# A change to a kernel

A Trainium2 kernel in raw Bass. Each change is traced through the code before it is run; then its result is given, and at the end why.

## The inputs

From the reference program:

~~~python
kernel_name = 'mk_flamingo_gated_d2_seqx_r8_d89b05'
~~~

The reference program's inputs, by name, type and shape:

~~~text
x: float32 [16, 64, 256]
ctx_2048: float32 [16, 64, 256]
mask_BxS2_ik0: int32 [16, 64]
g_xattn: float32 [2]
g_ffn: float32 [2]
L0_xattn_Wq: float32 [256, 256]
L0_xattn_bq: float32 [256]
L0_xattn_Wk: float32 [256, 256]
L0_xattn_bk: float32 [256]
L0_xattn_Wv: float32 [256, 256]
L0_xattn_bv: float32 [256]
L0_xattn_Wo: float32 [256, 256]
L0_xattn_bo: float32 [256]
L0_xattn_ln_gamma: float32 [256]
L0_xattn_ln_beta: float32 [256]
L0_xattn_residual_scale: float32 []
L0_ffn_rw1: float32 [256, 128]
L0_ffn_rw2: float32 [128, 8]
L0_ffn_w1: float32 [8, 256, 1024]
L0_ffn_b1: float32 [8, 1024]
L0_ffn_w2: float32 [8, 1024, 256]
L0_ffn_b2: float32 [8, 256]
L1_ffn_gate_weight: float32 [64, 256]
L1_ffn_inv_mapping: int32 [8, 8]
L1_ffn_mask_up_W: float32 [8, 256, 8]
L1_ffn_gate_W: float32 [8, 176, 256]
L1_ffn_gate_qa: float32 [8, 8, 8, 256]
L1_ffn_gate_qb: float32 [8, 8, 176, 8]
L1_ffn_gate_scale: float32 [8, 176]
L1_ffn_up_W: float32 [8, 176, 256]
L1_ffn_up_qa: float32 [8, 8, 8, 256]
L1_ffn_up_qb: float32 [8, 8, 176, 8]
L1_ffn_up_scale: float32 [8, 176]
L1_ffn_down_W: float32 [8, 256, 176]
L1_ffn_down_qa: float32 [8, 8, 8, 176]
L1_ffn_down_qb: float32 [8, 8, 256, 8]
L1_ffn_down_scale: float32 [8, 256]
L1_ffn_sh_gate_W: float32 [352, 256]
L1_ffn_sh_up_W: float32 [352, 256]
L1_ffn_sh_down_W: float32 [256, 352]
~~~

## The kernel

This version passes the check below. Parts that the changes do not touch are left out, as marked.

~~~python
from contextlib import ExitStack
import concourse.bass as bass
from concourse import mybir
ALU = mybir.AluOpType
ACT = mybir.ActivationFunctionType
AX = mybir.AxisListType
F32 = mybir.dt.float32
F32R = mybir.dt.float32r
I32 = mybir.dt.int32
ds = bass.ds
P = 128
B, S, D = 16, 64, 256
T = B * S
NT = T // P
KT = D // P
NH, HD = 16, 16
HT = P // HD
HP = NH // 2
# ... lines 19 to 25 left out
NSLOT, CAP, ST = 15, 255, 256
NS = 2
KR = K1 * R1
CH = 512
NCH = T // CH
TC = CH // P
# ... lines 32 to 35 left out
CLIP = 50.0
QSCALE = 1.0 / float(HD) ** 0.5
RES_MAX = 0.3
WX, WL, WD, WA, WN = 0, 1024, 1408, 1920, 2176
SD, SN = 3 * P * KT, 3 * P * KT + 2 * D
UB = 64
# ... lines 42 to 47 stand in the diff
    def __call__(self, instruction):
        instruction.then_inc(self.sem, 1)
        self.n += 1
    def wait(self):
        self.engine.wait_ge(self.sem, self.base + self.n)
def apart(engine, turns):
    engine.sem_inc(turns, 1)
def each(ap, n):
    p, a = ap.shape
    return ap.unsqueeze(2).broadcast_to([p, a, n])
def rows(ap, n):
    p, a = ap.shape
    return ap.unsqueeze(1).broadcast_to([p, n, a])
def build(nc, x_in, ctxT_in, ctxTt_in, ctx2_in, mask_in, gx_in, gf_in, wq_in, wk_in, wv_in, wo_in, bqk_in,
          rows_in, rs_in, rw1_in, rw2_in, w1_in, b1_in, w2_in, b2_in, gw_in, inv_in, mu_in, wf_in, sc_in,
          ws_in, out):
    with ExitStack() as ctx:
        psum = [ctx.enter_context(nc.psum_tensor(f"bank{i}", [P, 512], F32)) for i in range(8)]
        def buf(name, shape, dt=F32, where=ctx):
            return where.enter_context(nc.sbuf_tensor(name, shape, dt))
# ... lines 68 to 71 left out
        hmask = buf("hmask", [P, HT])
# ... lines 73 to 100 left out
        yg = nc.dram_tensor("moe_out", (CAP * NSLOT + 1, D), F32).ap()
        cg = nc.dram_tensor("moe_const", (NSLOT, D), F32).ap()
        xg_zero, routing_ready = sem("xg_zero"), sem("routing_ready")
# ... lines 104 to 121 stand in the diff
            rows_ready, turned = sem("norm_rows_ready"), sem("norm_turned")
            def __init__(self, hn, norms, turns):
                self.hn, self.halves, self.tiles = hn, 2 * norms, NT * turns
# ... lines 125 to 127 left out
            def statistics(self, dve, v, scale2=None, src=None, before=None, stats_done=False):
                src = x if src is None else src
                for half in range(2):
                    tiles = slice(half * NT // 2, (half + 1) * NT // 2)
# ... lines 132 to 139 left out
                    if scale2 is None:
                        nc.vector.tensor_scalar(var[:, tiles], mv[:, tiles, 1], EPS, None, ALU.add
                                                ).then_inc(self.var_ready, 1)
                    else:
                        nc.vector.tensor_scalar(var[:, tiles], mv[:, tiles, 1], scale2, EPS, ALU.mult,
                                                ALU.add).then_inc(self.var_ready, 1)
            def power(self, pool):
                for half in range(2):
                    tiles = slice(half * NT // 2, (half + 1) * NT // 2)
# ... lines 149 to 158 left out
            def transpose(self, pe):
                for t in range(NT):
                    pe.wait_ge(self.rows_ready, self.tiles + t + 1)
                    for k in range(KT):
                        at = k * 2 * P + (t % 2) * P
                        last = nc.tensor.transpose(psum[t // 2][:, at:at + P], self.hn[:, t, k * P:(k + 1) * P],
                                                   ident[:, :])
                    last.then_inc(self.turned, 1)
            def turned_bank(self, engine, j):
                engine.wait_ge(self.turned, self.tiles + 2 * j + 2)
                return psum[j][:, :].rearrange("p (k t) -> p k t", k=KT)
        s46 = ExitStack()
        far = buf("far", [P, S], F32, s46)
        lo_b = buf("lo_b", [P, S], F32, s46)
# ... lines 173 to 188 left out
        with ExitStack() as s1:
            def buf1(name, shape, dt=F32):
                return buf(name, shape, dt, s1)
            kT = buf1("kT", [P, KT, T])
            qT = buf1("qT", [P, KT, T])
            oT = buf1("oT", [P, KT, T])
            wo = buf1("wo", [P, KT, D])
            wv = buf1("wv", [P, KT, D])
            lrow = buf1("lrow", [P, 4, D])
# ... lines 198 to 204 stand in the diff
            ld = {n: sem(f"ld_{n}") for n in ("wk", "wqk", "rest", "small", "mask")}
            ld_x, ld_ctx = [sem(f"ld_x{h}") for h in range(2)], [sem(f"ld_ctx{h}") for h in range(2)]
# ... lines 207 to 210 left out
            with ExitStack() as s1a:
                ctxT = buf("ctxT", [P, KT, T], F32, s1a)
# ... lines 213 to 220 left out
                with nc.Block() as block:
                    @block.sync
                    def _(sp):
# ... lines 224 to 235 left out
                        for h in range(2):
                            sp.dma_start(mraw[h * S:(h + 1) * S, :], mask_in).then_inc(ld["mask"], 16)
# ... lines 238 to 240 left out
                        sp.dma_start(xg.rearrange("(p r) d -> p r d", p=P), rows(zrow[:, :], NSLOT * ST // P)
# ... lines 242 to 244 left out
                    def _(pool):
# ... lines 246 to 250 left out
                        g(nc.gpsimd.memset(hmask[:, :], 1.0))
# ... lines 252 to 254 left out
                                                ).then_inc(const_ready, 1)
                        g(nc.gpsimd.affine_select(out=hmask[:, :], in_=hmask[:, :], compare_op=ALU.is_ge, fill=0.0,
                                                  base=0, pattern=[[-HD, HT]], channel_multiplier=1))
# ... lines 258 to 263 stand in the diff
                            pool.wait_ge(vx_zero, h + 1)
                            nc.gpsimd.memset(vx[h * S:(h + 1) * S, :, :, h * VC + HD:h * VC + HD + 1], 1.0
                                             ).then_inc(vx_zero, 1)
                        pool.wait_ge(vx_zero, 3)
# ... lines 268 to 274 stand in the diff
                        n1.statistics(dve, v, before=lambda half: dve.wait_ge(ld_x[half], 16))
                        dve.wait_ge(ld["mask"], 32)
                        v(nc.vector.tensor_copy(mflt[:, :], mraw[:, :]))
# ... lines 278 to 282 left out
                        v(nc.vector.tensor_scalar(mcol[:, 1, :], mcol[:, 0, :], -1.0, CLIP, ALU.add, ALU.mult))
# ... lines 284 to 286 left out
                    def _(pe):
                        pe.wait_ge(ld["wk"], 16)
                        for c in range(NCH):
                            pe.wait_ge(ld_ctx[c], 16)
                            for m in range(KT):
                                for k in range(KT):
                                    last = nc.tensor.matmul(psum[4 + m * NCH + c][:, :], wk[:, k, m * P:(m + 1) * P],
                                                            ctxT[:, k, c * CH:(c + 1) * CH], start=(k == 0),
# ... lines 295 to 300 left out
                        for m in range(KT):
                            for c in range(NCH):
                                for k in range(KT):
                                    last = nc.tensor.matmul(psum[m * NCH + c][:, :], wq[:, k, m * P:(m + 1) * P],
                                                            hT[:, k, c * CH:(c + 1) * CH], start=(k == 0),
# ... lines 306 to 308 left out
                    def _(act):
                        a = Steps(act, act_step)
                        for c in range(NCH):
                            cols = slice(c * CH, (c + 1) * CH)
                            act.dma_start(ctxT[:, :, cols], ctxT_in.rearrange("(k p) t -> p k t", p=P)[:, :, cols]
# ... lines 314 to 321 left out
                        for c in range(NCH):
                            for m in range(KT):
                                act.wait_ge(k_done, c * KT + m + 1)
                                a(nc.scalar.activation(kT[:, m, c * CH:(c + 1) * CH], psum[4 + m * NCH + c][:, :],
# ... lines 326 to 329 left out
                        for m in range(KT):
                            for c in range(NCH):
                                act.wait_ge(q_done, m * NCH + c + 1)
                                nc.scalar.activation(qT[:, m, c * CH:(c + 1) * CH], psum[m * NCH + c][:, :],
                                                     ACT.Identity, bias=bqk[:, 0, m:m + 1], scale=QSCALE)
            with ExitStack() as s2:
                cv = buf("cv", [P, XR, KT, P], F32, s2)
                sc = buf("sc", [P, XC, CH], F32, s2)
                pt = buf("pt", [P, XC, CH], F32, s2)
                rc = buf("rc", [P, XR, NH], F32, s2)
                o = buf("o", [P, XR, NH, HD], F32, s2)
                cv_in = [sem(f"cv_in{j}") for j in range(XR)]
                v_done, vx_ready, s_done, sc_ready = sem("v_done"), sem("vx_ready"), sem("s_done"), sem("sc_ready")
                p_ready, pv_done, rc_ready, o_ready = sem("p_ready"), sem("pv_done"), sem("rc_ready"), sem("o_ready")
                o_turned, o_copied = sem("o_turned"), sem("o_copied")
                NI = B // XC
                with nc.Block() as block:
                    @block.sync
                    def _(sp):
                        with sp.Fori(0, NI) as it:
                            for j in range(XR):
                                sp.wait_ge(v_done, XR * it + j + 1)
                                sp.dma_start(cv[:, j, :, :],
                                             ctxTt_in[ds(XR * it + j, 1)].rearrange("o (k p) c -> p (o k) c", p=P)
                                             ).then_inc(cv_in[j], 16)
                    @block.gpsimd
                    def _(pool):
# ... lines 357 to 363 stand in the diff
                        pe.sem_inc(s_done, XC)
                        def values(tile):
                            n, s = tile
                            pe.wait_ge(o_copied, n + 1)
                            pe.wait_ge(cv_in[s], 16 * ((n - s) // XR) + 16 if isinstance(n, int)
                                       else (n - s) * (16 // XR) + 16)
                            for k in range(KT):
                                last = nc.tensor.matmul(psum[s][:, 0:D], cv[:, s, k, :], wv[:, k, :],
                                                        start=(k == 0), stop=(k == KT - 1))
# ... lines 373 to 388 stand in the diff
                            pe.wait_ge(o_ready, n + 1)
                            pe.wait_ge(vx_ready, 2 * (2 * n + 2))
                            pe.wait_ge(p_ready, 2 * n + 2 + XC)
                            for hp in range(HP):
                                for h in range(2):
                                    j = 2 * s + h
                                    last = nc.tensor.matmul(psum[6 + s][h * S:(h + 1) * S, hp * 2 * VC:(hp + 1) * 2 * VC],
                                                            pt[:, j, hp * S:(hp + 1) * S], vx[:, j, hp, :],
                                                            start=True, stop=True)
                                    if hp == HP - 1:
                                        last.then_inc(pv_done, 1)
                        def turn(tile):
                            n, s = tile
                            pe.wait_ge(o_ready, n + 1 + XR)
                            for k in range(KT):
                                last = nc.tensor.transpose(psum[s][:, k * P:(k + 1) * P],
                                                           o[:, s, k * HT:(k + 1) * HT, :].rearrange(
                                                               "p h d -> p (h d)"), ident[:, :])
                            last.then_inc(o_turned, 1)
                        def step(tile, nxt, _):
# ... lines 409 to 411 left out
                            if nxt is not None:
                                values(nxt)
                            pe.wait_ge(vx_ready, 4 * (tile[0] + 1))
# ... lines 415 to 424 stand in the diff
                            dve.wait_ge(v_done, n + 1 + XR)
                            dve.wait_ge(pv_done, 2 * n + 2)
                            for g in range(2):
                                bank = psum[s][:, 0:D].rearrange("p (q h d) -> p q h d", h=2, d=HD)
                                own = slice(g * S, (g + 1) * S)
                                for h in range(2):
                                    nc.vector.tensor_tensor(
                                        vx[h * S:(h + 1) * S, 2 * s + g, :, h * VC:h * VC + HD], bank[own, :, h, :],
                                        lrow[own, 0, :].rearrange("p (q h d) -> p q h d", h=2, d=HD)[:, :, h, :],
# ... lines 434 to 443 stand in the diff
                            dve.wait_ge(pv_done, 2 * n + 2 + XC)
                            dve.wait_ge(o_ready, n + 1)
                            heads = psum[6 + s][:, 0:HP * 2 * VC].rearrange("p (h c) -> p h c", c=VC)
# ... lines 447 to 449 left out
                            nc.vector.tensor_tensor(o[:, s, :, :], heads[:, :, 0:HD], each(rc[:, s, :], HD),
                                                    ALU.mult).then_inc(o_ready, 1)
                        def step(tile, nxt, _):
# ... lines 453 to 459 left out
                        over_tiles(dve, step)
                    @block.scalar
                    def _(act):
                        nc.scalar.preload_act_table(ACT.Exp)
                        act.sem_inc(p_ready, XC)
                        act.sem_inc(pv_done, XC)
                        act.sem_inc(o_turned, XR)
                        act.sem_inc(o_copied, XR)
                        def exponentials(tile):
# ... lines 469 to 475 stand in the diff
                                                     scale=mcol[:, 0, ds(b, 1)]).then_inc(p_ready, 1)
                        def step(tile, nxt, _):
# ... lines 478 to 480 left out
                            act.wait_ge(o_turned, n + 1 + XR)
                            apart(act, turns)
                            nc.scalar.activation(oT[:, :, ds(n * P, P)],
# ... lines 484 to 486 left out
                        over_tiles(act, step)
            with ExitStack() as s3:
# ... lines 489 to 499 left out
                with nc.Block() as block:
# ... lines 501 to 505 left out
                    def _(pool):
# ... lines 507 to 518 left out
                        for n, part in enumerate((order[:, 0:E0, :], order[:, E0:, :])):
                            nc.gpsimd.affine_select(out=part, in_=part, compare_op=ALU.is_ge, fill=0.0, base=n - 1,
# ... lines 521 to 525 left out
                    def _(pe):
# ... lines 527 to 535 left out
                        for c in range(NCH):
                            for k in range(KT):
                                last = nc.tensor.matmul(psum[4 + c][:, :], rw1[:, k, :], hT[:, k, c * CH:(c + 1) * CH],
# ... lines 539 to 587 left out
        with ExitStack() as s4:
# ... lines 589 to 611 left out
            with nc.Block() as block:
                @block.sync
                def _(sp):
# ... lines 615 to 621 left out
                    for i in range(NSLOT):
# ... lines 623 to 636 left out
                        sp.dma_start(b1s[:, i % 4, :], b1_in[:, ds(e * C0, C0)]).then_inc(b1_sem[i % 4], 16)
# ... lines 638 to 647 left out
                def _(pool):
                    for n, part in enumerate((xhi, xlo)):
                        nc.gpsimd.memset(part[:, :, :, ST - 1:ST].bitcast(F32), 0.0).then_inc(col_zero, 1)
# ... lines 651 to 654 left out
                    for h in range(2):
                        for bound, fill in ((far, -FAR), (lo_b, MASKED)):
                            part = bound[h * S:(h + 1) * S, :]
# ... lines 658 to 667 left out
                def _(pe):
# ... lines 669 to 678 left out
                    def turn(i):
# ... lines 680 to 683 left out
                        for t in range(2):
                            for k in range(KT):
                                at = k * ST + t * P
# ... lines 687 to 689 left out
                    def hidden(i):
# ... lines 691 to 695 left out
                        for m in range(C0):
# ... lines 697 to 700 left out
                            for k in range(KT):
                                at = k * I0 + m * P
# ... lines 703 to 708 left out
                    def output(i):
# ... lines 710 to 713 left out
                        for t in range(2):
                            n = 0
                            for m in range(C0):
                                if t == 0 and m % 2 == 0:
                                    pe.wait_ge(split_ready, 4 * i + m // 2 + 1)
                                at = 2048 + m * D
# ... lines 720 to 784 left out
                def _(dve):
# ... lines 786 to 813 left out
                    def position():
                        v(nc.vector.tensor_tensor(runs[:, 0, 4:, :], oh[:, 0, :, :], oh[:, 1, :, :], ALU.add))
                        v.wait()
                        for n, back in enumerate((1, 2, 4)):
                            step = nc.vector.tensor_tensor(runs[:, n + 1, 4:, :], runs[:, n, 4:, :],
                                                           runs[:, n, 4 - back:4 + NT - back, :], ALU.add)
                            v(step) if n < 2 else step.then_inc(runs_ready, 1)
                            v.wait()
                        for k in range(2):
                            nc.vector.tensor_reduce(cnt[:, k, :], oh[:, k, :, :].rearrange("p t e -> p e t"), AX.X,
                                                    ALU.add).then_inc(cnt_ready, 1)
# ... lines 825 to 895 left out
                    def split(i):
                        s = i % 2
                        for b in range(4):
                            dve.wait_ge(hi_ready, 4 * i + b + 1)
                            part = slice(2 * b, 2 * b + 2)
                            nc.vector.tensor_tensor(hlo[:, s, part, :].rearrange("p m t -> p (m t)"), ga[:, b, :],
                                                    hhi[:, s, part, :].rearrange("p m t -> p (m t)").bitcast(F32),
# ... lines 903 to 917 left out
        with ExitStack() as s5:
            hn = buf("hn5", [P, NT, D], F32, s5)
            ctxT = buf("ctxT5", [P, KT, T], F32, s5)
            qT = buf("qT5", [P, KT, T], F32, s5)
# ... lines 922 to 924 left out
            far_r = buf("far_r", [P, S], F32R, s5)
            ident_r = buf("ident_r", [P, P], F32R, s5)
            kx = buf("kx6", [P, XC, KT, HT, S], F32, s5)
            kx_ready = sem("kx6_ready")
# ... lines 929 to 933 left out
            with nc.Block() as block:
                @block.sync
                def _(sp):
                    sp.dma_start(ctxT[:, :, :], ctxT_in.rearrange("(k p) t -> p k t", p=P)).then_inc(ld5, 16)
# ... lines 938 to 943 left out
                def _(pool):
# ... lines 945 to 951 left out
                                ap=pos[:, k, t:t + 1], axis=0)).then_inc(yk_in[t // 2], 16)
                    for j in range(NT // 2):
                        pool.wait_ge(yk_in[j], 64)
# ... lines 955 to 961 stand in the diff
                        last = nc.tensor.transpose(psum[t // TC][0:2 * E0, (t % TC) * P:(t % TC + 1) * P],
                                                   wts[:, t, :, :].rearrange("p j e -> p (j e)"), ident[:, :])
                        if t % TC == TC - 1:
# ... lines 965 to 975 left out
                def _(dve):
                    v = dve_steps
                    dve.wait_ge(ce_in, 16)
                    nc.vector.tensor_tensor(cst[0:E0, :], cst[0:E0, :], ceg[:, :], ALU.add).then_inc(cst_ready, 1)
                    for j in range(NT // 2):
                        dve.wait_ge(add_done, 2 * j + 2)
                        v(nc.vector.tensor_tensor(x[:, 2 * j:2 * j + 2, :], x[:, 2 * j:2 * j + 2, :],
                                                  psum[4 + j][:, :].rearrange("p (t d) -> p t d", t=2), ALU.add))
                    v.wait()
                    def add(half):
                        tiles = range(half * NT // 2, (half + 1) * NT // 2)
                        for k in range(2):
                            for t in tiles:
                                dve.wait_ge(yk_in[t // 2], 64)
                                v(nc.vector.scalar_tensor_tensor(x[:, t, :], yk[:, k, t, :], t1[:, 6 + k, t:t + 1],
                                                                 x[:, t, :], ALU.mult, ALU.add))
                            v.wait()
                    n5.statistics(dve, v, before=add)
                    n5.normalise(dve)
                @block.scalar
                def _(act):
                    nc.scalar.activation(ident_r[:, :], ident[:, :], ACT.Copy)
                    for c in range(NCH):
                        act.wait_ge(w_turned, c + 1)
                        nc.scalar.activation(watT[:, c * CH:(c + 1) * CH], psum[c][0:2 * E0, :], ACT.Copy
                                             ).then_inc(w_copied, 1)
                    nc.scalar.activation(far_r[:, :], far[:, :], ACT.Copy)
                    for j in range(4):
                        nc.scalar.activation(qT[:, :, 2 * P * j:2 * P * (j + 1)], n5.turned_bank(act, j), ACT.Copy,
# ... lines 1005 to 1010 left out
            with ExitStack() as s6:
                qs = buf("qs6", [P, XC, KT, S], F32, s6)
                cv = buf("cv6", [P, XC, D], F32, s6)
                vx = buf("vx6", [P, XC, HP, 2 * VC], F32, s6)
                sm = buf("sm6", [P, XR, KT, HT, S], F32, s6)
                mx = buf("mx6", [P, XR, KT, HT], F32, s6)
                pt = buf("pt6", [P, XR, HP, P], F32, s6)
                rc = buf("rc6", [P, XR, NH], F32, s6)
                o = buf("o6", [P, XR, NH, HD], F32, s6)
                cv_in = [sem(f"cv6_in{j}") for j in range(XC)]
                vx_zero, qs_ready, vx_ready = sem("vx6_zero"), sem("qs6_ready"), sem("vx6_ready")
                s_done, s_read, e_ready = sem("s6_done"), sem("s6_read"), sem("e6_ready")
                p_turned, pt_ready, pv_done, o_added = sem("p6_turned"), sem("pt6_ready"), sem("pv6_done"), sem("o6_added")
                mask_step, out_step = sem("mask_step"), sem("out_step")
                NI = B // XC
                with nc.Block() as block:
                    @block.sync
                    def _(sp):
                        with sp.Fori(0, NI) as it:
                            for j in range(XC):
                                sp.wait_ge(vx_ready, 2 * (XC * it + j + 1))
                                src = ctx2_in[ds(XC * it + j, 1)].rearrange("o s d -> (o s) d")
                                for h in range(2):
                                    sp.dma_start(cv[h * S:(h + 1) * S, j, :], src).then_inc(cv_in[j], 16)
# ... lines 1035 to 1045 stand in the diff
                                                    whi[:, h, WN:WN + SN].bitcast(F32), ALU.subtract
                                                    ).then_inc(ws_ready, 1)
                    @block.tensor
                    def _(pe):
                        pe.sem_inc(s_done, XC)
                        pe.sem_inc(pv_done, XC)
                        def scores(tile, k):
                            n, s = tile
                            if k == 0:
                                pe.wait_ge(kx_ready, KT * (2 * n + 2))
                                pe.wait_ge(qs_ready, 2 * n + 2)
                            pe.wait_ge(s_read, KT * n + k + 1)
                            nc.tensor.matmul(psum[KT * s + k][:, :], ident_r[:, :], rows(far_r[:, :], HT),
                                             start=True, stop=False)
                            for h in range(2):
                                last = nc.tensor.matmul(psum[KT * s + k][h * S:(h + 1) * S, :],
                                                        qs[:, 2 * s + h, k, :],
                                                        kx[:, 2 * s + h, k, :, :].rearrange("p h s -> p (h s)"),
                                                        start=False, stop=True)
                            last.then_inc(s_done, 1)
                        def step(tile, nxt, _):
# ... lines 1067 to 1069 left out
                            for k in range(KT):
                                pe.wait_ge(e_ready, KT * n + k + 1 + KT * XR)
                                pe.wait_ge(pt_ready, KT * n + k + 1)
                                for q in range(HP // KT):
# ... lines 1074 to 1082 left out
                            pe.wait_ge(vx_ready, 2 * (2 * n + 2) + 2 * XC)
                            for hp in range(HP):
                                for h in range(2):
                                    last = nc.tensor.matmul(
                                        psum[6 + s][h * S:(h + 1) * S, hp * 2 * VC:(hp + 1) * 2 * VC],
                                        pt[:, s, hp, h * S:(h + 1) * S], vx[:, 2 * s + h, hp, :],
                                        start=True, stop=True)
                                    if hp == HP - 1:
# ... lines 1091 to 1093 left out
                        over_tiles(pe, step)
                    @block.vector
                    def _(dve):
                        dve.sem_inc(s_read, KT * XR)
                        dve.sem_inc(o_added, XR)
# ... lines 1099 to 1101 left out
                        for h in range(2):
                            v(nc.vector.memset(vx[h * S:(h + 1) * S, :, :, h * VC + HD:h * VC + HD + 1], 1.0))
                        def masked(tile):
# ... lines 1105 to 1107 left out
                            for k in range(KT):
                                dve.wait_ge(s_done, 2 * n + k + 1 + XC)
                                bank = psum[KT * s + k][:, :].rearrange("p (h s) -> p h s", s=S)
                                part = sm[:, s, k, :, :]
                                nc.vector.tensor_tensor(part, bank, rows(lo_b[:, :], HT), ALU.max
                                                        ).then_inc(s_read, 1)
                                dve.wait_ge(s_read, KT * n + k + 1 + KT * XR)
# ... lines 1115 to 1117 left out
                        def step(tile, nxt, _):
# ... lines 1119 to 1122 left out
                            dve.wait_ge(pv_done, 2 * n + 2 + XC)
                            dve.wait_ge(o_added, n + XR)
# ... lines 1125 to 1131 left out
                            nc.vector.tensor_tensor(rows_x, rows_x, o[:, s, :, :].rearrange("p h d -> p (h d)"),
                                                    ALU.add).then_inc(o_added, 1)
# ... lines 1134 to 1136 left out
                    def _(act):
                        act.sem_inc(e_ready, KT * XR)
                        act.sem_inc(pt_ready, KT)
                        act.sem_inc(p_turned, KT * XR)
                        act.sem_inc(vx_ready, 2 * XC)
                        def queries(tile):
                            n, s = tile
                            for h in range(2):
                                j = 2 * s + h
                                act.wait_ge(s_done, 2 * n + 2)
# ... lines 1147 to 1149 left out
                        def values(tile):
                            n, s = tile
                            for g in range(2):
                                j = 2 * s + g
                                act.wait_ge(cv_in[j], 32 * ((n - s) // XR) + 32 if isinstance(n, int)
# ... lines 1155 to 1162 left out
                        def exponentials(tile):
                            n, s = tile
                            for k in range(KT):
                                act.wait_ge(mask_step, 2 * (KT * n + k) + 2)
                                part = sm[:, s, k, :, :]
                                nc.scalar.activation(part, part, ACT.Exp).then_inc(e_ready, 1)
                        def step(tile, nxt, after):
                            n, s = tile
                            for k in range(KT):
                                act.wait_ge(p_turned, KT * n + k + 1 + KT * XR)
# ... lines 1173 to 1190 left out
        with ExitStack() as s7:
# ... lines 1192 to 1208 left out
            def load_group(sp, g):
                sp.dma_start(raw[:, 0:WN], wf_in[ds(g, 1)].rearrange("o p c -> (o p) c")).then_inc(w_loaded, 16)
# ... lines 1211 to 1215 left out
            def scale(pool, g):
# ... lines 1217 to 1221 left out
                nc.gpsimd.tensor_tensor(dn, dn, scb[S:P, 3 * P:NSC], ALU.mult).then_inc(scaled_ready, 1)
# ... lines 1223 to 1237 left out
            def low_part(pool, g, s, part):
                a, b = WPARTS[part]
                pool.wait_ge(wh_ready, 2 * g + part + 1)
# ... lines 1241 to 1246 left out
            with ExitStack() as s7a:
# ... lines 1248 to 1273 left out
                with nc.Block() as block:
# ... lines 1275 to 1280 left out
                    def _(pool):
# ... lines 1282 to 1291 left out
                        pool.sem_inc(iota_ready, 1)
# ... lines 1293 to 1353 left out
                with nc.Block() as block:
# ... lines 1355 to 1367 left out
                    def _(pe):
# ... lines 1369 to 1372 left out
                        def hidden(q):
# ... lines 1374 to 1378 left out
                            for j in range(3):
                                ops = []
                                for k in range(KT):
                                    at = WN + (k * 3 + j) * P
# ... lines 1383 to 1385 left out
                        def down(q):
                            h = q // NCH
                            pe.wait_ge(s_lo, 2 * q + 2)
                            for t in range(TC):
# ... lines 1390 to 1393 left out
                                for m, r in enumerate(UNITS):
                                    at = WN + SD + m * D
# ... lines 1396 to 1398 left out
                        def by_place(c):
# ... lines 1400 to 1405 left out
                            for t in range(TC):
                                at = (c * TC + t) * P
# ... lines 1408 to 1573 left out
            with ExitStack() as s8:
# ... lines 1575 to 1596 left out
                def wait(engine, name, value):
                    if not isinstance(value, int) or value > 0:
                        engine.wait_ge(q8[name], value)
                def item_of(g, s, c):
                    return dict(g=g, s=s, c=c, n=g * NCH + c)
                def pair(it, first=False, last=False):
# ... lines 1603 to 1617 left out
                with nc.Block() as block:
# ... lines 1619 to 1645 left out
                    def _(pe):
# ... lines 1647 to 1668 left out
                        def body(prev, i, nxt):
# ... lines 1670 to 1702 left out
                            if i is not None:
                                wait(pe, "walo_ready", n + 1)
                                for f, (w, a) in enumerate(((wlo, wahi), (whi, walo), (whi, wahi))):
                                    for j in range(2):
                                        r, at = slice(j * KR, (j + 1) * KR), WL + j * P
# ... lines 1708 to 1731 left out
                    def _(dve):
# ... lines 1733 to 1754 left out
                        def body(prev, i, nxt):
                            if i is not None:
                                n, c = i["n"], i["c"]
                                wait(dve, "qa_done", n + 1)
                                wait(dve, "we_ready", n + 1)
                                nc.vector.tensor_tensor(waf, psum[2][:, :], we[:, c, :], ALU.mult
                                                        ).then_inc(q8["waf_ready"], 1)
                                wait(dve, "wahi_ready", n + 1)
                                nc.vector.tensor_tensor(walo[:, :], waf, wahi[:, :].bitcast(F32), ALU.subtract
                                                        ).then_inc(q8["walo_ready"], 1)
                            if nxt is not None:
                                mix(nxt)
                            if prev is not None:
                                m, cp = prev["n"], prev["c"]
                                wait(dve, "dq_done", m + 1)
                                nc.vector.tensor_tensor(h1f[UB:P, :], psum[7][UB:P, :], we[UB:P, cp, :], ALU.mult
                                                        ).then_inc(q8["wadf_ready"], 1)
                                wait(dve, "wadhi_ready", m + 1)
                                nc.vector.tensor_tensor(h1lo[UB:P, cp, :], h1f[UB:P, :],
                                                        h1hi[UB:P, cp, :].bitcast(F32), ALU.subtract
                                                        ).then_inc(q8["wadlo_ready"], 1)
                            if i is not None:
                                n, c = i["n"], i["c"]
                                wait(dve, "dn_done", TC * (n - 1))
                                wait(dve, "t_done", 3 * n + 2)
                                wait(dve, "sg_ready", 2 * n + 1)
                                wait(dve, "hlo_ready", 2 * n)
                                nc.vector.tensor_tensor(h0f, sg0, psum[5][:, :], ALU.mult
                                                        ).then_inc(q8["hf_ready"], 1)
                            if prev is not None:
                                accumulate(prev, [0])
                            if i is not None:
                                wait(dve, "t_done", 3 * n + 3)
                                wait(dve, "sg_ready", 2 * n + 2)
                                nc.vector.tensor_tensor(h1f[0:IB, :], sg1[:, :], psum[6][UB:UB + IB, :], ALU.mult
                                                        ).then_inc(q8["hf_ready"], 1)
                            if prev is not None:
                                accumulate(prev, range(1, TC))
                            if i is not None:
                                wait(dve, "hhi_ready", 2 * n + 1)
                                nc.vector.tensor_tensor(h0lo[:, c, :], h0f, h0hi[:, c, :].bitcast(F32),
                                                        ALU.subtract).then_inc(q8["hlo_ready"], 1)
                                wait(dve, "hhi_ready", 2 * n + 2)
                                nc.vector.tensor_tensor(h1lo[0:IB, c, :], h1f[0:IB, :],
                                                        h1hi[0:IB, c, :].bitcast(F32), ALU.subtract
                                                        ).then_inc(q8["hlo_ready"], 1)
# ... lines 1801 to 1804 left out
                    def _(act):
# ... lines 1806 to 1820 left out
                        def body(prev, i, nxt):
                            if i is not None:
                                n, c = i["n"], i["c"]
                                wait(act, "we_done", n + 1)
                                wait(act, "wadf_ready", n - 1)
                                nc.scalar.activation(we[:, c, :], psum[3][:, :], ACT.Copy).then_inc(q8["we_ready"], 1)
                                wait(act, "waf_ready", n + 1)
                                nc.scalar.activation(wahi[:, :], waf, ACT.Copy).then_inc(q8["wahi_ready"], 1)
                            if i is not None and i["c"] == 1:
                                high(i, 1)
                            if nxt is not None:
                                mix(nxt)
                            if prev is not None:
                                m, cp = prev["n"], prev["c"]
                                wait(act, "wadf_ready", m + 1)
                                nc.scalar.activation(h1hi[UB:P, cp, :], h1f[UB:P, :], ACT.Copy
                                                     ).then_inc(q8["wadhi_ready"], 1)
                            if i is not None:
                                n, c = i["n"], i["c"]
                                wait(act, "t_done", 3 * n + 1)
                                wait(act, "hf_ready", 2 * n)
                                nc.scalar.activation(sg0, psum[4][:, :], ACT.Silu).then_inc(q8["sg_ready"], 1)
                                wait(act, "t_done", 3 * n + 3)
                                nc.scalar.activation(sg1[:, :], psum[6][0:IB, :], ACT.Silu).then_inc(q8["sg_ready"], 1)
                                wait(act, "hf_ready", 2 * n + 1)
                                nc.scalar.activation(h0hi[:, c, :], h0f, ACT.Copy).then_inc(q8["hhi_ready"], 1)
                                wait(act, "hf_ready", 2 * n + 2)
                                nc.scalar.activation(h1hi[0:IB, c, :], h1f[0:IB, :], ACT.Copy
                                                     ).then_inc(q8["hhi_ready"], 1)
                                if c == 0:
                                    high(i, 0)
# ... lines 1852 to 1929 left out
~~~

## The check

Each version is built for the chip and then run in the instruction-level simulator with its race detector on. The run must end, and the outputs must be finite and agree with the reference within bounds. A version can fail by a data race, a semaphore race, a deadlock, NaN or inf, wrong values, a read of memory that it has not written, or a refusal by the build. The simulator fills memory that was never written with NaN and refuses most reads of bytes that still belong to an earlier tile. The race detector takes semaphore waits and drains, with what follows from them, as order. Queue order serves between TensorE's matmuls and transposes, except in the row-tile case below; on another engine it does not order a compute instruction's write after an earlier compute instruction's read, whatever the distance. It also counts as data races, when nothing orders them, two engines on one PSUM bank and 32-partition quadrant, reads included; two matmuls from different row tiles of one tiling mode into one bank and quadrant; and two Pool instructions in which different Q7 cores both read or both write the same 16 partitions, the cores being counted from each operand's start partition. A wait on an engine's compute instruction covers its earlier compute instructions. Most reads of SBUF or PSUM bytes last written under another tensor's name are refused, padding included.

## Change 1, to the kernel above

~~~diff
--- before.py
+++ after.py
@@ -42,6 +42,7 @@
 NSC = 3 * P + D
 MS = 3 * K1
 XC, XR = 4, 2
+NR = P // 32
 class Steps:
     def __init__(self, engine, sem, base=0):
         self.engine, self.sem, self.base, self.n = engine, sem, base, 0
@@ -104,18 +105,22 @@
         y_stored = sem("y_stored")
         def slot_rows(table, i):
             return table[CAP * i:CAP * i + ST, :].rearrange("(t p) d -> p t d", p=P)
-        def split_keys(pool, keysT, kx, kx_ready, b, j):
+        def split_keys(pool, keysT, kx, kx_ready, b, j, mask):
             for k in range(KT):
                 keys = keysT[:, k, ds(b * S, S)]
-                nc.gpsimd.tensor_tensor(kx[:, j, k, :, :], rows(keys, HT), each(hmask[:, :], S), ALU.mult
+                nc.gpsimd.tensor_tensor(kx[:, j, k, :, :], rows(keys, mask.shape[1]), each(mask, S), ALU.mult
                                         ).then_inc(kx_ready, 1)
-        def over_tiles(engine, step):
+        def over_tiles(engine, step, unrolled=False):
             def body(it, last):
                 for s in range(XR):
                     after = [(XR * it + s + d, (s + d) % XR) for d in range(3)]
                     step(*(None if last and s + d >= XR else after[d] for d in range(3)))
-            with engine.Fori(0, NT // XR - 1) as it:
-                body(it, False)
+            if unrolled:
+                for it in range(NT // XR - 1):
+                    body(it, False)
+            else:
+                with engine.Fori(0, NT // XR - 1) as it:
+                    body(it, False)
             body(NT // XR - 1, True)
         class Norm:
             var_ready, rstd_ready = sem("norm_var_ready"), sem("norm_rstd_ready")
@@ -198,7 +203,8 @@
             mcol = buf1("mcol", [P, 2, B])
             rs2 = buf1("rs2", [P, 2])
             zrow = buf1("zrow", [P, D])
-            kx = buf1("kx", [P, XC, KT, HT, S])
+            kx = buf1("kx", [P, XC, KT, 2, S])
+            pmask = buf1("pmask", [P, 6])
             kx_ready = sem("kx_ready")
             vx = buf1("vx", [P, XC, HP, 2 * VC])
             vx_zero = sem("vx_zero")
@@ -258,6 +264,10 @@
                         g.wait()
                         g(nc.gpsimd.affine_select(out=hmask[:, :], in_=hmask[:, :], compare_op=ALU.is_ge, fill=0.0,
                                                   base=HD - 1, pattern=[[HD, HT]], channel_multiplier=-1))
+                        g.wait()
+                        g(nc.gpsimd.tensor_tensor(pmask[:, 0:4], hmask[:, 0:4], hmask[:, 4:8], ALU.add))
+                        g.wait()
+                        g(nc.gpsimd.tensor_tensor(pmask[:, 4:6], pmask[:, 0:2], pmask[:, 2:4], ALU.add))
                         n1.power(pool)
                         nc.gpsimd.memset(vx[:, :, :, :], 0.0).then_inc(vx_zero, 1)
                         for h in range(2):
@@ -268,7 +278,7 @@
                         g.wait()
                         pool.wait_ge(act_step, 2 + KT)
                         for j in range(XC):
-                            split_keys(pool, kT, kx, kx_ready, j, j)
+                            split_keys(pool, kT, kx, kx_ready, j, j, pmask[:, 4:6])
                     @block.vector
                     def _(dve):
                         v = dve_steps
@@ -357,7 +367,7 @@
                         with pool.Fori(1, NI) as it:
                             for j in range(XC):
                                 pool.wait_ge(s_done, XC * it + j + 1)
-                                split_keys(pool, kT, kx, kx_ready, XC * it + j, j)
+                                split_keys(pool, kT, kx, kx_ready, XC * it + j, j, pmask[:, 4:6])
                     @block.tensor
                     def _(pe):
                         pe.sem_inc(v_done, XR)
@@ -373,16 +383,17 @@
                             last.then_inc(v_done, 1)
                         def scores(tile):
                             n, s = tile
+                            pe.wait_ge(sc_ready, NR * n + NR * XR)
                             for h in range(2):
                                 j = 2 * s + h
                                 pe.wait_ge(kx_ready, KT * (2 * n + h + 1))
-                                pe.wait_ge(sc_ready, 2 * n + h + 1)
-                                for hp in range(HP):
-                                    k, q = hp // (HP // KT), 2 * (hp % (HP // KT))
-                                    last = nc.tensor.matmul(psum[2 + j][:, hp * S:(hp + 1) * S],
-                                                            kx[:, j, k, q:q + 2, :],
-                                                            qT[:, k, ds((2 * n + h) * S, S)],
-                                                            start=True, stop=True)
+                                for k in range(KT):
+                                    at = (h * KT + k) * S
+                                    for r in range(NR):
+                                        own = slice(32 * r, 32 * r + 32)
+                                        last = nc.tensor.matmul(psum[2 + r][:, at:at + S], kx[own, j, k, :, :],
+                                                                qT[own, k, ds((2 * n + h) * S, S)],
+                                                                start=True, stop=True)
                                 last.then_inc(s_done, 1)
                         def product(tile):
                             n, s = tile
@@ -415,10 +426,10 @@
                             turn(tile)
                         scores((0, 0))
                         values((0, 0))
-                        over_tiles(pe, step)
+                        over_tiles(pe, step, unrolled=True)
                     @block.vector
                     def _(dve):
-                        dve.sem_inc(sc_ready, XC)
+                        dve.sem_inc(sc_ready, NR * XR)
                         dve.sem_inc(o_ready, XR)
                         def values(tile):
                             n, s = tile
@@ -434,10 +445,13 @@
                                         ALU.add).then_inc(vx_ready, 1)
                         def clip(tile):
                             n, s = tile
-                            for h in range(2):
-                                dve.wait_ge(s_done, 2 * n + h + 1 + XC)
-                                dve.wait_ge(p_ready, 2 * n + h + 1)
-                                nc.vector.tensor_scalar(sc[:, 2 * s + h, :], psum[2 + 2 * s + h][:, :], CLIP, -CLIP,
+                            dve.wait_ge(s_done, 2 * n + 2 + XC)
+                            dve.wait_ge(p_ready, 2 * n + 2)
+                            pair = sc[:, 2 * s:2 * s + 2, :].rearrange("p j (k r q) -> p j k r q", k=KT, r=NR)
+                            for r in range(NR):
+                                part = psum[2 + r][:, 0:2 * KT * S]
+                                nc.vector.tensor_scalar(pair[:, :, :, r, :],
+                                                        part.rearrange("p (j k q) -> p j k q", j=2, k=KT), CLIP, -CLIP,
                                                         ALU.min, ALU.max).then_inc(sc_ready, 1)
                         def divide(tile):
                             n, s = tile
@@ -469,7 +483,7 @@
                             n, s = tile
                             for h in range(2):
                                 b, j = 2 * n + h, 2 * s + h
-                                act.wait_ge(sc_ready, b + 1 + XC)
+                                act.wait_ge(sc_ready, NR * (n + 1) + NR * XR)
                                 act.wait_ge(pv_done, b + 1)
                                 apart(act, turns)
                                 nc.scalar.activation(pt[:, j, :], sc[:, j, :], ACT.Exp, bias=mcol[:, 1, ds(b, 1)],
@@ -955,7 +969,7 @@
                     n5.power(pool)
                     pool.wait_ge(ld5, 16)
                     for j in range(2):
-                        split_keys(pool, ctxT, kx, kx_ready, j, j)
+                        split_keys(pool, ctxT, kx, kx_ready, j, j, hmask[:, :])
                 @block.tensor
                 def _(pe):
                     for t in range(NT):
@@ -1035,11 +1049,11 @@
                     @block.gpsimd
                     def _(pool):
                         for j in range(2, XC):
-                            split_keys(pool, ctxT, kx, kx_ready, j, j)
+                            split_keys(pool, ctxT, kx, kx_ready, j, j, hmask[:, :])
                         with pool.Fori(1, NI) as it:
                             for j in range(XC):
                                 pool.wait_ge(s_done, XC * it + 2 * (j // 2) + 2)
-                                split_keys(pool, ctxT, kx, kx_ready, XC * it + j, j)
+                                split_keys(pool, ctxT, kx, kx_ready, XC * it + j, j, hmask[:, :])
                         for h in range(NS):
                             pool.wait_ge(wsh_ready, h + 1)
                             nc.gpsimd.tensor_tensor(wlo[:, h, WN:WN + SN], raw[:, h * SN:(h + 1) * SN],
~~~

### Trace

1. Hunks in order.
   - `NR = P // 32` is 4.
   - `split_keys` gains `mask`; its width comes from `mask.shape[1]`.
   - `over_tiles` gains `unrolled`.
   - `kx` of s1 shrinks from `[P, XC, KT, HT, S]` to `[P, XC, KT, 2, S]`; `pmask` `[P, 6]` is new.
   - Pool adds two adds into `pmask`, with `g.wait()` around them.
   - Both s1/s2 calls to `split_keys` pass `pmask[:, 4:6]`.
   - `scores` uses 32-row slices into banks `psum[2 + r]` and one `sc_ready` wait.
   - PE is unrolled; the seed of `sc_ready` becomes `NR * XR` = 8.
   - `clip` reads banks 2 to 5, once each per tile; `exponentials` waits on new `sc_ready` values.
   - The s5/s6 calls pass `hmask[:, :]`.

2. Mask contents. `hmask[p, h]` is 1 where p // 16 == h, from the two `affine_select`s on `HD`. `pmask[:, 0:4]` adds columns h and h + 4, which gives (p // 16) mod 4 == c. `pmask[:, 4:6]` adds c and c + 2, which gives the parity of p // 16. Within rows 32r to 32r + 31 the two columns select the first and second head of the pair, as needed.

3. Is `pmask` ordered? A `g.wait()` stands before each add, after the last write of `hmask` and after the first add. The final add is followed by the `g.wait()` that precedes `pool.wait_ge(act_step, 2 + KT)` and the `split_keys` loop. The buffer lives in s1, so it is still alive in s2. All operands start at partition 0, so each Q7 core stays on its own 16 partitions. The two extra `g(...)` raise the count of the step semaphore. The definition of `g` and any later base taken from it are left out, so nothing is concluded from that.

4. Shapes in `split_keys`. `rows(keys, 2)` is [128, 2, 64], `each(pmask[:, 4:6], 64)` is [128, 2, 64], and the output `kx[:, j, k, :, :]` is [128, 2, 64]. In s5/s6 `hmask[:, :]` has width 8, as `kx6` needs. Every SBUF operand is legal for GpSimd. `kx` falls from 16 KiB to 4 KiB per partition, so the 24 bytes of `pmask` cause no space problem.

5. Matmul operands. `kx[own, j, k, :, :]` is the stationary operand, [32, 128]; `qT[own, k, 64 columns]` is moving, [32, 64]; both start at 32r, so rows 0, 32, 64, 96. The Trainium skill (TensorE page) describes four K=32 row tiles sliced at `32i`. The output is [128, 64] at `at = (h * KT + k) * S`, which is 0, 64, 128, 192; the end, 256 columns, is inside a 512-column bank. `start=True` clears flags for the bank, but no group here accumulates over another, so data in the other columns stays.

6. Do row tiles meet in one bank? Row tile r writes only `psum[2 + r]`; r = 0..3 gives banks 2, 3, 4, 5. In s2, `values` and `turn` use `psum[s]` (0, 1) and `product` uses `psum[6 + s]`. No two row tiles share a bank.

7. Is one increment enough for four row tiles? `last` is k = 1, r = 3, and only that matmul of each h increments `s_done`. The TensorE page of the Trainium skill states that matmuls finish in program order even when packed in row tiles, and the check's rule lets a wait cover the engine's earlier instructions. So `s_done` stands for all eight matmuls of that h.

8. Both slots now use the same columns of the same banks. Can scores of n + 1 overwrite what `clip(n)` still reads? PE waits `sc_ready >= 4n + 8`.
   - n = 0: 8, the seed alone.
   - n = 1: 12, so all four `clip(0)` instructions are done.
   - n = 4: 24, clips 0 to 3.
   - n = 7: 36, clips 0 to 6.
   
   The total reaches 40. Each DVE read of a bank is therefore over before PE writes it again. In the other direction, `clip(n)` waits `s_done >= 2n + 6`, seed 4 plus both batches of tile n: 6 at n = 0, 14 at n = 4, 20 at n = 7. PE and DVE never hold one of banks 2 to 5 together.

9. Reuse of `sc`. `clip(n)` writes slots 2s, 2s + 1, read by exponentials of tile n - 2. It waits `p_ready >= 2n + 2`; the seed is 4 and tiles 0 to n - 2 add 2(n - 1), giving exactly 2n + 2. For n = 0 and 1 the seed suffices. `exponentials` waits `4(n + 1) + 8`: 12 at n = 0, 40 at n = 7, which is after all four clips of its tile. Since each clip writes one r stripe of both batches, the full count is the right one for either h.

10. Reuse of `kx`. Pool overwrites slot j for b = 4·it + j after `s_done >= b + 1`. With the seed of 4, batch b - 4 is finished; at it = 1, j = 0 the wait is 5, met by the first h of tile 0. PE waits `kx_ready >= 2(2n + h + 1)`, two increments per batch: 2 for batch 0, 32 for batch 15. Both directions hold.

11. Layout. The old column was hp·S with k = hp // 4 and pair hp % 4. `pair` splits `sc` as k = 2, r = 4, q = 64, so stripe r of block k is column (4k + r)·64, which is the same place. `part` as j = 2, k = 2, q = 64 matches `at`. Rows are parity·64 + key, as before, so `pt` and `vx` pair up in `product` unchanged. The output view `[P, 2, 2, 64]` has free steps 512, 256, 1, so j and k could merge; input and output shapes agree, and each instruction has one PSUM input.

12. Does the tighter coupling lock up? `scores(n + 1)` now needs `clip(n)`, where before it needed `clip(n - 1)`. The order inside the steps of PE, DVE and ACT is partly left out. `clip(n)` needs only `scores(n)` and exponentials of n - 2. Exponentials of n - 2 need `clip(n - 2)` and `pv_done >= 2n - 3` or 2n - 2, which with the seed of 4 means products up to tile n - 4. Those precede `scores(n + 1)` in PE order. If DVE runs `values(n)` before `clip(n)`, it needs `v_done` of tile n, which PE issues after `scores(n)` and before reaching `scores(n + 1)` in the next step. `divide(n - 1)` needs `product(n - 1)`, also before that point if PE takes `scores(nxt)` within step n. No cycle appears among the printed dependencies.

13. Unrolling. NT // XR - 1 = 3, so `it` takes 0, 1, 2, then the final body has it = 3. `n` is an int, and `values` takes the branch `16 * ((n - s) // XR) + 16`: 16, 32, 48, 64, against `sp` loading each slot once per trip. The counts equal those of the register form. Only DVE increments `sc_ready`, in its own queue, so no wait on it has two sources.

14. Weighing. No printed line is left open into a failure. The riskiest access is PE's write to `psum[2 + r]` for the next tile while DVE may still clip the last one; `pe.wait_ge(sc_ready, NR * n + NR * XR)` closes it. What remains is the build's acceptance of 32-row fp32 tiles and the unseen step bodies. The forecast is a pass.

Verdict before the run: it passes the check (chance of passing: 82 in 100).

### Result

The version passed the check. It also gave the right result on a Trainium2 chip.

## Why change 1 passed

A near version failed with a data race:

~~~text
PsumBankConflict: PSUM bank conflict (core 0): PE WRITE(bank2) and the earlier DVE READ(bank2) both use PSUM bank 2, partitions 0-31, and nothing orders them: the earlier instruction is DVE instruction #32 and engine PE is only synchronized with DVE instructions through #31.
Prior Instruction I-735 : DVE TensorScalarPtr wait:S[p_ready]>=2 out=[dt.float32@sc_set:[[2048, 128], [256, 4], [1, 64]]] in=[dt.float32@bank2_set:[[512, 128], [1, 256]], 50, -50] op0=AluOpType.min reverse0=False op1=AluOpType.max reverse1=False apply_transpose=False is_tensor_scalar_addr=False is_scalar_tensor_tensor=False is_tensor_tensor_scan=False negate_second_output=False  update:S[sc_ready]++1
[cut]
~~~

From that version to this one:

~~~diff
--- before.py
+++ after.py
@@ -384,10 +384,10 @@
                         def scores(tile):
                             n, s = tile
-                            pe.wait_ge(sc_ready, NR * (n + 1))
+                            pe.wait_ge(sc_ready, NR * n + NR * XR)
                             for h in range(2):
                                 j = 2 * s + h
                                 pe.wait_ge(kx_ready, KT * (2 * n + h + 1))
                                 for k in range(KT):
-                                    at = (j * KT + k) * S
+                                    at = (h * KT + k) * S
                                     for r in range(NR):
                                         own = slice(32 * r, 32 * r + 32)
@@ -450,5 +450,5 @@
                             pair = sc[:, 2 * s:2 * s + 2, :].rearrange("p j (k r q) -> p j k r q", k=KT, r=NR)
                             for r in range(NR):
-                                part = psum[2 + r][:, s * CH // 2:(s + 1) * CH // 2]
+                                part = psum[2 + r][:, 0:2 * KT * S]
                                 nc.vector.tensor_scalar(pair[:, :, :, r, :],
                                                         part.rearrange("p (j k q) -> p j k q", j=2, k=KT), CLIP, -CLIP,
~~~

The likeliest break was the sharing of banks 2 to 5. `scores` now writes all four banks for every tile, one row tile per bank, and `clip` reads all four for every tile, where earlier each slot had its own two banks. PE's write for tile n must therefore follow every `clip` read of tile n - 1. `pe.wait_ge(sc_ready, NR * n + NR * XR)` does this: with the seed `NR * XR` = 8 and four increments per tile, tile 1 waits for 12, which is reached only after all of clip(0), and tile 7 waits for 36.

The near version waited `NR * (n + 1)`, which is 8 at n = 1, so the seed alone met it. It gave the two slots different columns (`at = (j * KT + k) * S`), but the check judges bank and 32-partition quadrant, and the PSUM page says disjoint columns of one bank still collide. The message names the reader: a `TensorScalarPtr` with `S[p_ready]>=2` on `bank2`, which is clip(0) at r = 0 (`2 * n + 2` = 2), with PE synchronized only through DVE #31. The PE instruction is cut; it is likely the tile 1 matmul of r = 0.

In the other direction `dve.wait_ge(s_done, 2 * n + 2 + XC)` holds the reads back until both batches are written.

The trace in hindsight. Step 8 decided it: recounted, the waits 8, 12, 24 and 36 cover the clips of no tile, 0, 0 to 3 and 0 to 6. It names the very pair that raced in the near version, PE's write against `clip` of the tile before. Step 6 closes the row-tile risk with one bank per row tile.

Step 12 rested partly on left-out step bodies, and step 3 left the effect of the extra `g(...)` counts open. The pass in the simulator settles both there, together with step 14's doubt whether the build takes 32-row fp32 tiles. The chip run gave the right result as well.

To carry over. When two pipeline slots that had separate PSUM banks come to share them, check that the writer's wait counts past its seed to the other engine's reads of the immediately preceding tile; separate columns in the bank do not make the overlap safe.
